# A change to a kernel

A Trainium2 kernel in raw Bass for eight cores. Each change is traced through the code before it is run; then its result is given, and at the end why.

## The inputs

From the reference program:

~~~python
kernel_name = 'mk_decoder_preln_d1_seqx_r4_030a76'
~~~

The reference program's inputs, by name, type and shape, before any split over the cores:

~~~text
x: float32 [8, 256, 256]
ctx_1024: float32 [8, 77, 256]
L0_attn_Wq: float32 [256, 256]
L0_attn_Wk: float32 [256, 256]
L0_attn_Wv: float32 [256, 256]
L0_attn_Wo: float32 [256, 256]
L0_xattn_Wq: float32 [256, 256]
L0_xattn_bq: float32 [256]
L0_xattn_Wk: float32 [256, 256]
L0_xattn_bk: float32 [256]
L0_xattn_Wv: float32 [256, 256]
L0_xattn_bv: float32 [256]
L0_xattn_Wo: float32 [256, 256]
L0_xattn_bo: float32 [256]
L0_ffn_w1: float32 [1024, 256]
L0_ffn_conv_w: float32 [1024, 1, 3]
L0_ffn_conv_b: float32 [1024]
L0_ffn_w2: float32 [256, 1024]
~~~

## The kernel

This version passes the check below. Parts that the changes do not touch are left out, as marked.

~~~python
from contextlib import ExitStack
import numpy as np
import concourse.bass as bass
from concourse import mybir
ALU = mybir.AluOpType
ACT = mybir.ActivationFunctionType
AX = mybir.AxisListType
F32 = mybir.dt.float32
BF16 = mybir.dt.bfloat16
NCORES = 8
P = 128
T, D = 256, 256
TT = T // P
DK = D // P
NH, HD = 16, 16
NS = 77
FH = 1024
NC = FH // P
ROW = 32
Q_NORM, K_NORM, INV_POS, INV_NEG = HD, HD + 1, HD + 2, HD + 3
DROWS = HD + 4
PAIRS = NH // 2
G = 4
NG = NH // G
GROUPS = TT * NG
CH = G * TT * P
L8 = P // HD
XB = G * NS
EPS = 1e-5
TINY = 1e-16
HUGE = 1e16
RMAX = 1e6
ROUND = 12582912.0
ONE_ROOT = (4, 5, 6, 7)
ACT_RELU = (0, 1)
POOL_SUMS = (0, 1, 2, 3)
IN_B = (1, 3, 5)
CONV_PAIRS = (0, 1)
SILU_ORDER = (0, 2, 3, 1)
POOL_YZ = (1,)
ACT_ZQ = 3
ZQ_ORDER = (0, 2, 3, 1)
TAPS = 3
def layer(nc, x, ctxT, wqk, wv, wo, xwq, xbqk, xwkv, xbv, xwo, xbo, w1, cw, cb, w2, ident_d, parity_d, out):
    with ExitStack() as stack:
        def sb(name, shape, dt=F32):
            return stack.enter_context(nc.sbuf_tensor(name, shape, dt))
        def ps(name, shape):
            return stack.enter_context(nc.psum_tensor(name, shape, F32))
        def sem(name):
            return stack.enter_context(nc.semaphore(name))
        ident = sb("ident", [P, P])
        parity = sb("parity", [P, 2])
        ones = sb("ones", [P, P])
        ident_b = sb("ident_b", [P, P], BF16)
        minus_half = sb("minus_half", [P, TT])
        minus_round, plus_round = sb("minus_round", [P, 1]), sb("plus_round", [P, 1])
        Wqk = sb("Wqk", [P, DK, 2 * D])
        Wv, Wo = sb("Wv", [P, DK, D]), sb("Wo", [P, DK, D])
        XWq, XWo = sb("XWq", [P, DK, D]), sb("XWo", [P, DK, D])
        XWkv = sb("XWkv", [P, DK, 2 * D])
        bqk = sb("bqk", [P, 2, DK])
        bv = sb("bv", [NS, D])
# ... lines 64 to 67 left out
        CW, CB = sb("CW", [P, NC, 3]), sb("CB", [P, NC])
        wsum, wmean, wrec = sb("wsum", [P, 2, 2]), sb("wmean", [P, 2]), sb("wrec", [P, 2])
        X = sb("X", [P, TT, D])
        XN = sb("XN", [P, TT, D])
        XNT = sb("XNT", [P, DK, T])
        NRM = sb("NRM", [P, TT, 2, NH])
        ONE_N, NOT0, INV = (sb(s, [P, TT, 2, NH]) for s in ("ONE_N", "NOT0", "INV"))
        OTHER = sb("OTHER", [P, 2, TT, NH])
        E = sb("E", [P, 3, TT, NH, ROW])
        QKT = sb("QKT", [P, NG, 2, T])
        INVT = sb("INVT", [P, NG, T])
        V = sb("V", [P, TT, NH, ROW])
        U = sb("U", [P, GROUPS, CH])
        S = sb("S", [P, GROUPS, CH])
        R1 = sb("R1", [P, GROUPS - len(ONE_ROOT), CH])
        SQ = R1[:, 0, :].rearrange("p (t s h d) -> p t s h d", t=TT, s=2, d=HD)
        OT = sb("OT", [P, TT, NG * P])
        RZ = sb("RZ", [P, TT, NH])
        Z = sb("Z", [P, TT, D])
        ZT = sb("ZT", [P, TT, DK, P])
        CT = sb("CT", [P, DK, NS])
        KX = sb("KX", [P, DK, 2, NS])
        VX = sb("VX", [NS, NH, ROW])
        X1B = sb("X1B", [P, TT, D])
        EXNT = sb("EXNT", [P, TT, DK, P])
        QX = sb("QX", [P, TT, DK, P])
        MX = sb("MX", [P, TT, NH])
        def late(first, n, form="p c -> p c", **sizes):
            place = E[:, :, :, :, :].rearrange("p s t h r -> p (s t h r)")
            return place[:, first:first + n].rearrange(form, **sizes)
        PX = R1[:, :, :].rearrange("p m c -> p (m c)")[:, 0:TT * NH * NS].rearrange("p (t h s) -> p t h s", t=TT, s=NS)
        PXT = sb("PXT", [NS, TT, NH, P])
        OX = late(0, L8 * P, "p (l t) -> p l t", l=L8)
        RX = sb("RX", [P, 2, 4, G])
        ZX = late(L8 * P, G * P, "p (j l d) -> p j l d", j=G, l=L8)
        ZXT = sb("ZXT", [P, DK, T])
        X2 = sb("X2", [P, TT, D])
        FXN = sb("FXN", [P, TT, D])
        XQT = sb("XQT", [P, DK, T], BF16)
# ... lines 107 to 109 left out
        HC = U[:, 0:3, :].rearrange("p m c -> p (m c)")[:, 0:NC * (T + 2)].rearrange("p (c t) -> p c t", c=NC)
        Y = S[:, 0:2, :].rearrange("p m c -> p (m c)").rearrange("p (c t) -> p c t", c=NC)
        HM = sb("HM", [P, TT, NC // 2])
        YZ = S[:, 2:4, :].rearrange("p m c -> p (m c)").rearrange("p (c t) -> p c t", c=NC)
        ZQ = U[:, 3, :].bitcast(BF16).rearrange("p (c t) -> p c t", c=NC)
        TAP = S[:, NG:NG + 2, :].rearrange("p m c -> p (m c)")[:, 0:TAPS * 2 * len(CONV_PAIRS) * P].rearrange("p (k c f) -> p k c f", k=TAPS, f=P)
        OUT = Z
        pA = ps("pA", [P, 4, 512])
        pB_banks = ps("pB", [P, 4, 512])
        pB = [pB_banks[:, i, :] for i in range(4)]
# ... lines 120 to 122 left out
        x_in, id_in, ctx_in, wv_in, late_in, out_done = (
            sem(s) for s in ("x_in", "id_in", "ctx_in", "wv_in", "late_in", "out_done"))
        f_step = [sem(f"f_step{tt}") for tt in range(TT)]
        wqk_in = [sem(f"wqk{k}_in") for k in range(DK)]
        wst_in = [sem(f"w{i + 1}_in") for i in range(2)]
        c_set, e_set, id_made = sem("c_set"), sem("e_set"), sem("id_made")
        w_abs, w_tot, w_mean, w_rec, w_ready = (
            sem(s) for s in ("w_abs", "w_tot", "w_mean", "w_rec", "w_ready"))
        w_scaled, w_cut = ([sem(f"{s}{i + 1}") for i in range(2)] for s in ("w_scaled", "w_cut"))
        kv_full, kv_read = sem("kv_full"), sem("kv_read")
        xT_full, xT_read, qk_full, qk_sq, qk_put, v_full, v_read = (
            sem(s) for s in ("xT_full", "xT_read", "qk_full", "qk_sq", "qk_put", "v_full", "v_read"))
        n_sum, n_put, i_put = (sem(s) for s in ("n_sum", "n_put", "i_put"))
        n_step = sem("n_step")
        eT_full, r_full, d_made, rm_made, u_made, u_x = (
            sem(s) for s in ("eT_full", "r_full", "d_made", "rm_made", "u_made", "u_x"))
        s_made, sum_made, last_sum_made, ln_made, w_made = (
            sem(s) for s in ("s_made", "sum_made", "last_sum_made", "ln_made", "w_made"))
        pv_full, ot_read, ob_full, rz_made, z_made, zT_full, zT_read, y_full = (
            sem(s) for s in ("pv_full", "ot_read", "ob_full", "rz_made", "z_made", "zT_full", "zT_read", "y_full"))
        x1b_made, exT_full, exT_read, qx_full, qx_read, sx_full, mx_made, sx_read, px_made = (
            sem(s) for s in ("x1b_made", "exT_full", "exT_read", "qx_full", "qx_read", "sx_full", "mx_made", "sx_read", "px_made"))
        pT_full, xo_full, ox_put, xb_full, rx_made, zx_made, zxT_full, yx_full, x2_made = (
            sem(s) for s in ("pT_full", "xo_full", "ox_put", "xb_full", "rx_made", "zx_made", "zxT_full", "yx_full", "x2_made"))
        am_made, iv_made, f_rounded, xq_full, xq_read, sr_full, sr_read = (
            sem(s) for s in ("am_made", "iv_made", "f_rounded", "xq_full", "xq_read", "sr_full", "sr_read"))
        edge_set, h_full, h_read, tap1, tap0, tap2, taps_made, conv_full, act_made, hm_step, hT_full, hm_made = (
            sem(s) for s in ("edge_set", "h_full", "h_read", "tap1", "tap0", "tap2", "taps_made", "conv_full", "act_made", "hm_step", "hT_full", "hm_made"))
        z_step, zr_full, zr2_full, zr_read, yz_made, yz_made_p, yz_rounded, zq_made_a, zq_made, f_full, o_made = (
            sem(s) for s in ("z_step", "zr_full", "zr2_full", "zr_read", "yz_made", "yz_made_p", "yz_rounded", "zq_made_a", "zq_made", "f_full", "o_made"))
        norms = {}
        def y_bank(tt):
            return (pA[:, 0, 0:D], pB[1][:, 0:D])[tt]
        sources = (lambda tt: X[:, tt, :], y_bank, lambda tt: pA[:, tt, 0:D])
        for s, src, dst in zip("BEF", sources, (XN, XN, FXN)):
            norms[s] = dict(src=src, dst=dst, st=sb(s + "st", [P, TT, 6]), mv=sb(s + "mv", [P, TT, 2]),
                            ve=sb(s + "ve", [P, TT]), rs=sb(s + "rs", [P, TT]), stats=sem(s + "_stats"),
                            moments=sem(s + "_moments"), vareps=sem(s + "_vareps"), rstd=sem(s + "_rstd"), xn=sem(s + "_xn"))
        x_v = x.rearrange("b (t p) d -> p (b t) d", p=P)
        out_v = out.rearrange("b (t p) d -> p (b t) d", p=P)
        def flat(ap):
            return ap.rearrange("p a b -> p (a b)")
        def dve_stats(v, s, tt):
            n = norms[s]
            v.bn_stats(n["st"][:, tt, :], n["src"](tt)).then_inc(n["stats"], 1)
        def dve_variance(v, s, tts):
            n, a, m = norms[s], tts[0], tts[-1] + 1
            v.wait_ge(n["stats"], m)
            for tt in tts:
                v.bn_aggr(n["mv"][:, tt, :], n["st"][:, tt, :]).then_inc(n["moments"], 1)
            v.wait_ge(n["moments"], m)
            v.tensor_scalar(n["ve"][:, a:m], n["mv"][:, a:m, 1], EPS, None, ALU.add).then_inc(n["vareps"], len(tts))
        def dve_moments(v, s, tts):
            for tt in tts:
                dve_stats(v, s, tt)
            dve_variance(v, s, tts)
        def pool_rstd(g, s, tts):
            n, a, m = norms[s], tts[0], tts[-1] + 1
            g.wait_ge(n["vareps"], m)
            g.tensor_tensor(n["rs"][:, a:m], n["ve"][:, a:m], minus_half[:, a:m], ALU.pow).then_inc(n["rstd"], len(tts))
        def dve_normalise(v, s, tt):
            n = norms[s]
            v.wait_ge(n["rstd"], tt + 1)
            v.tensor_scalar(n["dst"][:, tt, :], n["src"](tt), n["mv"][:, tt, 0:1], n["rs"][:, tt:tt + 1],
                            ALU.subtract, ALU.mult).then_inc(n["xn"], 1)
        def pe_transposes(pe, bank, src, tt):
            for k in range(DK):
                last = pe.transpose(bank[:, k * P:(k + 1) * P], src[:, tt, k * P:(k + 1) * P], ident[:, :])
            return last
        def pe_warm(pe, n, bank, src):
            for _ in range(n):
                pe.matmul(bank, src[:, :], src[:, :].unsqueeze(1).broadcast_to([P, 4, P]), start=True, stop=True)
        def pe_xT(pe, tt):
            pe.wait_ge(norms["B"]["xn"], tt + 1)
            pe_transposes(pe, pB[tt], XN, tt).then_inc(xT_full, 1)
        def pe_qk(pe, k):
            pe.wait_ge(wqk_in[k], 16)
            for tt in range(TT):
                pe.wait_ge(xT_read, tt + 1)
                last = pe.matmul(pB[2 + tt][:, :], XNT[:, k, tt * P:(tt + 1) * P], Wqk[:, k, :], start=(k == 0), stop=(k == DK - 1))
                if k == DK - 1:
                    last.then_inc(qk_full, 1)
        def pe_v(pe):
            for tt in range(TT):
                for k in range(DK):
                    last = pe.matmul(pB[0][:, tt * D:(tt + 1) * D], XNT[:, k, tt * P:(tt + 1) * P], Wv[:, k, :], start=(k == 0), stop=(k == DK - 1))
            last.then_inc(v_full, 1)
        CHUNKS = [("QK", 0), ("INV", 0), ("QK", 1), ("QK", 2), ("INV", 1), ("QK", 3)]
        ACT_CHUNKS = (0, 3, 5)
        DVE_CHUNKS = (1, 2, 4)
        def chunk_read(pe, n):
            which = n in DVE_CHUNKS
            pe.wait_ge(eT_read[which], (ACT_CHUNKS, DVE_CHUNKS)[which].index(n) + 1)
        def chunk_bank(n):
            return pB[1 + (n + 1) % 3]
# ... lines 218 to 234 left out
        def chunk_put(copy, n):
            what, c = CHUNKS[n]
            dst = QKT[:, c] if what == "QK" else INVT[:, 2 * c:2 * c + 2]
            return copy(dst.rearrange("p s t -> p (s t)"), chunk_bank(n)[:, :]).then_inc(eT_read[n in DVE_CHUNKS], 1)
        def group_banks(m):
            return pB_banks if m in IN_B else pA
# ... lines 241 to 259 left out
        def distances(m):
            return group_banks(m)[:, :, 0:T]
        def inverses(m):
            return group_banks(m)[:, :, T:2 * T]
# ... lines 264 to 276 left out
        def pe_ob(pe, tt):
            pe.wait_ge(ot_read, tt + 1)
            for g in range(NG):
                last = pe.transpose(pB[1 - tt][:, g * P:(g + 1) * P], OT[:, tt, g * P:(g + 1) * P], ident[:, :])
            last.then_inc(ob_full, 1)
        def pe_zT(pe, tt):
            pe.wait_ge(z_made, tt + 1)
            pe.wait_ge(*((w_mean, 1) if tt == 0 else (kv_read, 5)))
            pe_transposes(pe, pB[2 + tt][:, 0:D], Z, tt).then_inc(zT_full, 1)
        def pe_residual(pe, bank, src, tt):
            pe.matmul(bank, ident[:, :], src[:, tt, :], start=True, stop=False)
        def pe_y(pe, tt):
            pe.wait_ge(zT_read, tt + 1)
            for k in range(DK):
                last = pe.matmul(y_bank(tt), ZT[:, tt, k, :], Wo[:, k, :], start=False, stop=(k == DK - 1))
            last.then_inc(y_full, 1)
        def pe_kv(pe):
            pe.wait_ge(ctx_in, 16 * 5)
            pe.wait_ge(u_made, IN_B[-1] + 1)
            for o in range(DK):
                for k in range(DK):
                    pe.matmul(pB[3][:, o * NS:(o + 1) * NS], XWkv[:, k, o * P:(o + 1) * P], CT[:, k, :], start=(k == 0), stop=(k == DK - 1))
            for k in range(DK):
                last = pe.matmul(pB[3][0:NS, D:2 * D], CT[:, k, :], XWkv[:, k, D:2 * D], start=(k == 0), stop=(k == DK - 1))
            last.then_inc(kv_full, 1)
        def pe_wtot(pe):
            pe.wait_ge(w_abs, 4)
            pe.wait_ge(c_set, 4)
            pe.wait_ge(u_made, IN_B[-1] + 1)
            for n in range(2):
                last = pe.matmul(pB[2][:, 0:2], ones[:, :], wsum[:, n, :], start=(n == 0), stop=(n == 1))
            last.then_inc(w_tot, 1)
        def pe_exT(pe, tt):
            pe.wait_ge(norms["E"]["xn"], tt + 1)
            pe_transposes(pe, pB[2 + tt][:, 0:D], XN, tt).then_inc(exT_full, 1)
        def pe_qx(pe, tt):
            pe.wait_ge(exT_read, tt + 1)
            for o in range(DK):
                for k in range(DK):
                    last = pe.matmul(pB[2 + tt][:, D + o * P:D + (o + 1) * P], XWq[:, k, o * P:(o + 1) * P], EXNT[:, tt, k, :], start=(k == 0), stop=(k == DK - 1))
            last.then_inc(qx_full, 1)
        def pe_sx(pe, tt, b):
            pe.wait_ge(qx_read, DK * (tt + 1))
            if tt == 0:
                pe.wait_ge(x1b_made, 1)
                pe.wait_ge(kv_read, 5)
            else:
                pe.wait_ge(pT_read[b % 2], b // 2 + 1)
            rows = slice(ROW * b, ROW * (b + 1))
            for o in range(DK):
                last = pe.matmul(pA[:, b, o * 2 * NS:(o + 1) * 2 * NS], QX[rows, tt, o, :],
                                 KX[rows, o].rearrange("p e s -> p (e s)"), start=True, stop=True)
            last.then_inc(sx_full, 1)
        def pe_pT(pe, tt, b):
            pe.wait_ge(px_made, NG * tt + b + 1)
            for j in range(G):
                last = pe.transpose(pA[0:NS, b, j * P:(j + 1) * P], PX[:, tt, G * b + j, :], ident[:, :])
            last.then_inc(pT_full, 1)
        def pe_xo(pe, tt, b):
            pe.wait_ge(pT_read[b % 2], NG // 2 * tt + b // 2 + 1)
            if b == 0:
                pe.wait_ge(x1b_made, TT)
            if b == 0 and tt == 1:
                pe.wait_ge(ox_put, 2)
            for i in range(G):
                h = 8 * (i // 2) + 2 * b + i % 2
                g, j = divmod(h, G)
                bank = pB[1] if tt == 0 else pB[g // 2]
                last = pe.matmul(bank[ROW * j:ROW * (j + 1), g * P:(g + 1) * P], VX[:, h, :], PXT[:, tt, G * b + i, :], start=True, stop=True)
            last.then_inc(xo_full, 1)
        def pe_xb(pe, i):
            if i == 0:
                pe.wait_ge(ox_put, 6)
            for l in range(4):
                last = pe.transpose(pB[2 + i][:, l * P:(l + 1) * P], OX[:, 4 * i + l, :], ident[:, :])
            last.then_inc(xb_full, 1)
        def pe_zxT(pe):
            pe.wait_ge(zx_made, 2)
            pe.wait_ge(qx_read, DK * TT)
            for j in range(G):
                last = pe.transpose(pB[3 * (j // 2)][:, j % 2 * P:(j % 2 + 1) * P], ZX[:, j].rearrange("p l d -> p (l d)"), ident[:, :])
            last.then_inc(zxT_full, 1)
        def pe_yx(pe, tt):
            for k in range(DK):
                if tt == 0:
                    for read in zxT_read:
                        pe.wait_ge(read, k + 1)
                last = pe.matmul(pA[:, tt, 0:D], ZXT[:, k, tt * P:(tt + 1) * P], XWo[:, k, :], start=False, stop=(k == DK - 1))
            last.then_inc(yx_full, 1)
        def pe_xqT(pe, tt):
            pe.wait_ge(f_rounded, tt + 1)
            pe_transposes(pe, (pB[3], pB[0])[tt][:, 0:D], FXN, tt).then_inc(xq_full, 1)
        def pe_spread(pe, column, bank, full):
            for tt in range(TT):
                last = pe.matmul(bank[:, tt * P:(tt + 1) * P], column[:, tt:tt + 1].broadcast_to([P, P]), ident[:, :], start=True, stop=True)
            last.then_inc(full, 1)
        def pe_srow(pe):
            pe.wait_ge(iv_made, 1)
            pe_spread(pe, iv[:, 0], pB[1], sr_full)
        def pe_zrow(pe):
            pe.wait_ge(z_step, 2)
            pe_spread(pe, rc[:, 1], pB[1], zr_full)
            pe_spread(pe, rc[:, 1], pB[2], zr2_full)
        def pe_h(pe, i):
            if i == 0:
                pe.wait_ge(xq_read, TT)
                pe.wait_ge(w_ready, 1)
                pe.wait_ge(x2_made, TT)
            for c in (2 * i, 2 * i + 1):
                for k in range(DK):
                    last = pe.matmul(pA[:, i, (c % 2) * T:(c % 2 + 1) * T], W1[:, k, c * P:(c + 1) * P], XQT[:, k, :], start=(k == 0), stop=(k == DK - 1))
            last.then_inc(h_full, 1)
        def conv_bank(c):
            return pB[(2, 3, 0, 2)[c]][:, 0:T]
        def pe_conv(pe, c):
            i = c // 2
            pe.wait_ge(h_read, i + 1)
            if c == 3:
                pe.wait_ge(act_made, 1)
            pe.wait_ge(taps_made, TAPS)
            pe.wait_ge(edge_set, 1)
            for k in range(TAPS):
                last = pe.matmul(conv_bank(c), TAP[:, k, 2 * CONV_PAIRS.index(i) + c % 2, :], HC[:, c, k:k + T],
                                 start=(k == 0), stop=(k == TAPS - 1))
            last.then_inc(conv_full, 1)
        def pe_hT(pe, i):
            pe.wait_ge(h_read, i + 1)
            pe.wait_ge(act_made, 2 * SILU_ORDER.index(i) + 2)
            for tt in range(TT):
                for c in range(2):
                    last = pe.transpose(pA[:, i, (tt * 2 + c) * P:(tt * 2 + c + 1) * P], Y[:, 2 * i + c, tt * P:(tt + 1) * P], ident[:, :])
            last.then_inc(hT_full, 1)
        def pe_f(pe):
            pe.wait_ge(w_ready, 2)
            for i in range(NC // 2):
                if ZQ_ORDER[i] == ACT_ZQ:
                    pe.wait_ge(zq_made_a, 1)
                else:
                    pe.wait_ge(zq_made, DVE_ZQ.index(ZQ_ORDER[i]) + 1)
                chunks = (2 * ZQ_ORDER[i], 2 * ZQ_ORDER[i] + 1)
                for tt in range(TT):
                    for c in chunks:
                        last = pe.matmul((pB[3], pB[0])[tt][:, 0:D], ZQ[:, c, tt * P:(tt + 1) * P], W2[:, c, :],
# ... lines 420 to 422 left out
        def dve_sum(v, tt):
            v.wait_ge(qk_sq, tt + 1)
            v.tensor_reduce(NRM[:, tt], SQ[:, tt], AX.X, ALU.add).then_inc(n_sum, 1)
        def qk_heads(tt):
            return pB[2 + tt][:, :].rearrange("p (s h d) -> p s h d", s=2, d=HD)
        def dve_norms(v):
            v.wait_ge(n_sum, TT)
            v.tensor_scalar(ONE_N[:, :, :, :], NRM[:, :, :, :], -1.0, 1.0, ALU.mult, ALU.add).then_inc(n_step, 1)
            v.wait_ge(e_set, 3)
            for s, column in enumerate((Q_NORM, K_NORM)):
                v.tensor_scalar(E[:, s, :, :, column], NRM[:, :, s], -0.5, None, ALU.mult).then_inc(n_put, 1)
            v.wait_ge(n_step, 1)
            v.tensor_scalar(NOT0[:, :, :, :], ONE_N[:, :, :, :], TINY, None, ALU.add).then_inc(n_step, 1)
            v.tensor_scalar(OTHER[:, 0], ONE_N[:, :, 0], 0.0, HUGE, ALU.is_lt, ALU.mult).then_inc(n_step, 1)
            v.tensor_scalar(OTHER[:, 1], ONE_N[:, :, 0], 0.0, -HUGE, ALU.is_ge, ALU.mult).then_inc(n_step, 1)
            v.wait_ge(n_step, 2)
            v.reciprocal(INV[:, :, :, :], NOT0[:, :, :, :]).then_inc(n_step, 1)
            v.wait_ge(n_step, 5)
            for i, side in enumerate((ALU.max, ALU.min)):
                v.scalar_tensor_tensor(out=E[:, 0, :, :, INV_POS + i], in0=INV[:, :, 0], scalar=0.0, in1=OTHER[:, i], op0=side, op1=ALU.add).then_inc(i_put, 1)
            for i, side in enumerate((ALU.max, ALU.min)):
                v.tensor_scalar(E[:, 2, :, :, INV_POS + i], INV[:, :, 1], 0.0, None, side).then_inc(i_put, 1)
        def dve_eT(v, n):
            v.wait_ge(eT_full, n + 1)
            chunk_put(v.tensor_copy, n)
        def group_of(place, m):
            return place[:, m, :].rearrange("p (i t) -> p i t", i=G)
        def dve_recip(v, m):
            v.wait_ge(r_full, m + 1)
            v.tensor_scalar(group_of(U, m), inverses(m), RMAX, -2.0, ALU.min, ALU.mult).then_inc(rm_made, 1)
        def dve_u(v, m):
            if m in ACT_RELU:
                v.wait_ge(d_made, ACT_RELU.index(m) + 1)
                v.scalar_tensor_tensor(out=group_of(U, m), in0=inverses(m), scalar=RMAX, in1=group_of(S, m),
                                       op0=ALU.min, op1=ALU.mult).then_inc(u_made, 1)
            else:
                v.wait_ge(rm_made, m - len(ACT_RELU) + 1)
                v.scalar_tensor_tensor(out=group_of(U, m), in0=distances(m), scalar=0.0, in1=group_of(U, m),
                                       op0=ALU.min, op1=ALU.mult).then_inc(u_made, 1)
        def dve_x(v, m):
            v.wait_ge(u_made, m + 1)
            v.scalar_tensor_tensor(out=S[:, m, :], in0=U[:, m, :], scalar=1.0, in1=U[:, m, :], op0=ALU.add, op1=ALU.mult).then_inc(u_x, 1)
        def dve_kv(v):
            v.wait_ge(kv_full, 1)
            for o in range(DK):
                for e in range(2):
                    v.tensor_scalar(KX[:, o, e, :], pB[3][:, o * NS:(o + 1) * NS], bqk[:, 1, o:o + 1], parity[:, e:e + 1], ALU.add, ALU.mult).then_inc(kv_read, 1)
            v.wait_ge(c_set, 3)
            v.tensor_tensor(VX[:, :, 0:HD], pB[3][0:NS, D:2 * D].rearrange("p (h d) -> p h d", d=HD),
                            bv[:, :].rearrange("p (h d) -> p h d", d=HD), ALU.add).then_inc(kv_read, 1)
        def dve_ot(v, tt):
            v.wait_ge(pv_full, NG * (tt + 1))
            v.tensor_copy(OT[:, tt, :], pB[0][:, :]).then_inc(ot_read, 1)
        def dve_z(v, tt):
            v.wait_ge(ob_full, tt + 1)
            o = pB[1 - tt][:, :].rearrange("p (h c) -> p h c", c=ROW)
            v.reciprocal(RZ[:, tt, :], o[:, :, HD]).then_inc(rz_made, 1)
            v.wait_ge(rz_made, tt + 1)
            v.tensor_tensor(Z[:, tt, :].rearrange("p (h d) -> p h d", d=HD), o[:, :, 0:HD],
                            RZ[:, tt, :].unsqueeze(2).broadcast_to([P, NH, HD]), ALU.mult).then_inc(z_made, 1)
        def dve_x1b(v, tt):
            v.wait_ge(late_in, 16 * 6)
            v.tensor_tensor(X1B[:, tt, :], norms["E"]["src"](tt), bo[:, :], ALU.add).then_inc(x1b_made, 1)
        def dve_zT(v, tt):
            v.wait_ge(zT_full, tt + 1)
            v.tensor_copy(flat(ZT[:, tt]), pB[2 + tt][:, 0:D]).then_inc(zT_read, 1)
        def dve_exT(v, tt):
            v.wait_ge(exT_full, tt + 1)
            v.tensor_copy(flat(EXNT[:, tt]), pB[2 + tt][:, 0:D]).then_inc(exT_read, 1)
        def dve_qx(v, tt):
            v.wait_ge(qx_full, tt + 1)
            for o in range(DK):
                v.tensor_scalar(QX[:, tt, o, :], pB[2 + tt][:, D + o * P:D + (o + 1) * P], bqk[:, 0, o:o + 1], None, ALU.add).then_inc(qx_read, 1)
        def dve_max(v, tt, b):
            v.wait_ge(sx_full, NG * tt + b + 1)
            s = pA[:, b, 0:XB].rearrange("p (h s) -> p h s", s=NS)
            v.tensor_reduce(MX[:, tt, G * b:G * (b + 1)], s, AX.X, ALU.max).then_inc(mx_made, 1)
        def dve_less_max(v, tt, b):
            s = pA[:, b, 0:XB].rearrange("p (h s) -> p h s", s=NS)
            v.wait_ge(mx_made, NG * tt + b + 1)
            v.tensor_tensor(PX[:, tt, G * b:G * (b + 1), :], s, MX[:, tt, G * b:G * (b + 1)].unsqueeze(2).broadcast_to([P, G, NS]),
                            ALU.subtract).then_inc(sx_read, 1)
        def dve_softmax(v, tt):
            for b in range(NG):
                dve_max(v, tt, b)
                if b:
                    dve_less_max(v, tt, b - 1)
            dve_less_max(v, tt, NG - 1)
        def dve_pT(v, tt, b):
            v.wait_ge(pT_full, NG * tt + b + 1)
            v.tensor_copy(flat(PXT[:, tt, G * b:G * (b + 1), :]), pA[0:NS, b, :]).then_inc(pT_read[b % 2], 1)
        def dve_zx(v, i):
            v.wait_ge(xb_full, i + 1)
            o = pB[2 + i][:, :].rearrange("p (l j c) -> p l j c", l=4, j=G)
            v.reciprocal(RX[:, i], o[:, :, :, HD]).then_inc(rx_made, 1)
            v.wait_ge(rx_made, i + 1)
            v.tensor_tensor(ZX[:, :, 4 * i:4 * i + 4, :].rearrange("p j l d -> p l j d"), o[:, :, :, 0:HD],
                            RX[:, i].unsqueeze(3).broadcast_to([P, 4, G, HD]), ALU.mult).then_inc(zx_made, 1)
        def dve_zxT(v):
            v.wait_ge(zxT_full, 1)
            zxT_put(v.tensor_copy, 1)
        def dve_centre(v, tt):
            n = norms["F"]
            v.wait_ge(n["moments"], tt + 1)
            v.tensor_scalar(n["dst"][:, tt, :], n["src"](tt), n["mv"][:, tt, 0:1], None, ALU.subtract).then_inc(n["xn"], 1)
        def act_centre(a, tt):
            n = norms["F"]
            a.wait_ge(n["moments"], tt + 1)
            a.activation(n["dst"][:, tt, :], n["src"](tt), ACT.Identity, scale=-1.0, bias=n["mv"][:, tt, 0:1]).then_inc(n["xn"], 1)
        def dve_absmax(v, tt):
            v.wait_ge(norms["F"]["xn"], tt + 1)
            v.tensor_reduce(am[:, 0, tt:tt + 1], FXN[:, tt, :], AX.X, ALU.max, apply_absolute_value=True).then_inc(am_made, 1)
        def dve_centre_x(v, tt):
            n = norms["B"]
            dve_stats(v, "B", tt)
            v.wait_ge(n["stats"], tt + 1)
            v.bn_aggr(n["mv"][:, tt, :], n["st"][:, tt, :]).then_inc(n["moments"], 1)
            v.wait_ge(n["moments"], tt + 1)
            v.tensor_scalar(XN[:, tt, :], X[:, tt, :], n["mv"][:, tt, 0:1], None, ALU.subtract).then_inc(n["xn"], 1)
        def dve_vareps_x(v):
            n = norms["B"]
            v.tensor_scalar(n["ve"][:, :], n["mv"][:, :, 1], EPS, None, ALU.add).then_inc(n["vareps"], TT)
        def dve_largest(v, tt):
            n = norms["F"]
            v.wait_ge(n["rstd"], tt + 1)
            v.wait_ge(am_made, tt + 1)
            v.tensor_scalar(ac[:, 0, tt:tt + 1], am[:, 0, tt:tt + 1], n["rs"][:, tt:tt + 1], 1e-5, ALU.mult, ALU.max).then_inc(f_step[tt], 1)
        def dve_largest_recip(v, tt):
            v.wait_ge(f_step[tt], 1)
            v.reciprocal(rc[:, 0, tt:tt + 1], ac[:, 0, tt:tt + 1]).then_inc(f_step[tt], 1)
        def dve_quant_scale(v, tt):
            v.wait_ge(f_step[tt], 2)
            v.tensor_scalar(sc[:, tt:tt + 1], rc[:, 0, tt:tt + 1], norms["F"]["rs"][:, tt:tt + 1], (127.0, -127.0)[tt], ALU.mult, ALU.mult).then_inc(f_step[tt], 1)
        def dve_quant(v, tt):
            v.wait_ge(f_step[tt], 3)
            v.tensor_scalar(FXN[:, tt, :], FXN[:, tt, :], sc[:, tt:tt + 1], ROUND, ALU.mult, ALU.add).then_inc(f_rounded, 1)
        def dve_unscale(v):
            v.tensor_scalar(iv[:, 0, :], ac[:, 0, :], wmean[:, 0:1], 1.0 / 127.0, ALU.mult, ALU.mult).then_inc(iv_made, 1)
        def dve_edges(v):
            v.wait_ge(pv_full, NG)
            v.memset(HC[:, :, 0:T + 2:T + 1], 0.0).then_inc(edge_set, 1)
        def dve_h(v, i):
            v.wait_ge(h_full, i + 1)
            if i == 0:
                v.wait_ge(sr_read, 1)
            v.tensor_tensor(HC[:, 2 * i:2 * i + 2, 1:T + 1], pA[:, i, :].rearrange("p (c t) -> p c t", c=2),
                            srow[:, :].unsqueeze(1).broadcast_to([P, 2, T]), ALU.mult).then_inc(h_read, 1)
        def dve_taps(v, i):
            v.wait_ge(edge_set, 1)
            for n, c in enumerate((2 * i, 2 * i + 1)):
                v.wait_ge(tap1, 2 * DVE_PAIRS.index(i) + n + 1)
                v.scalar_tensor_tensor(out=Y[:, c, :], in0=HC[:, c, 0:T], scalar=CW[:, c, 0:1], in1=Y[:, c, :], op0=ALU.mult, op1=ALU.add).then_inc(tap0, 1)
            for n, c in enumerate((2 * i, 2 * i + 1)):
                v.wait_ge(tap0, 2 * DVE_PAIRS.index(i) + n + 1)
                v.scalar_tensor_tensor(out=Y[:, c, :], in0=HC[:, c, 2:T + 2], scalar=CW[:, c, 2:3], in1=Y[:, c, :], op0=ALU.mult, op1=ALU.add).then_inc(tap2, 1)
        def dve_hm(v, i):
            v.wait_ge(hT_full, SILU_ORDER.index(i) + 1)
            v.tensor_reduce(HM[:, :, i], pA[:, i, :].rearrange("p (t c) -> p t c", t=TT), AX.X, ALU.max, apply_absolute_value=True).then_inc(hm_step, 1)
        def dve_quant2(v):
            v.wait_ge(hm_step, NC // 2)
            v.tensor_reduce(am[:, 1, :], HM[:, :, :], AX.X, ALU.max).then_inc(hm_made, 1)
            v.wait_ge(hm_made, 1)
            v.tensor_scalar(ac[:, 1, :], am[:, 1, :], 1e-5, 1.0 / 127.0, ALU.max, ALU.mult).then_inc(z_step, 1)
            v.wait_ge(z_step, 1)
            v.reciprocal(rc[:, 1, :], ac[:, 1, :]).then_inc(z_step, 1)
            v.tensor_scalar(iv[:, 1, :], ac[:, 1, :], wmean[:, 1:2], None, ALU.mult).then_inc(z_step, 1)
        def scale_y(e, i, row, done):
            e.tensor_tensor(YZ[:, 2 * i:2 * i + 2, :], Y[:, 2 * i:2 * i + 2, :], row.unsqueeze(1).broadcast_to([P, 2, T]), ALU.mult).then_inc(done, 1)
        def dve_zq(v, i):
            if i in POOL_YZ:
                v.wait_ge(yz_made_p, POOL_YZ.index(i) + 1)
            else:
                v.wait_ge(yz_made, DVE_YZ.index(i) + 1)
            v.tensor_scalar(flat(ZQ[:, 2 * i:2 * i + 2, :]), flat(YZ[:, 2 * i:2 * i + 2, :]), ROUND, ROUND, ALU.add, ALU.subtract).then_inc(zq_made, 1)
        def dve_out(v, tt):
            v.wait_ge(f_full, tt + 1)
            v.wait_ge(x2_made, tt + 1)
            v.wait_ge(z_step, 3)
            v.scalar_tensor_tensor(out=OUT[:, tt, :], in0=(pB[3], pB[0])[tt][:, 0:D], scalar=iv[:, 1, tt:tt + 1],
                                   in1=X2[:, tt, :], op0=ALU.mult, op1=ALU.add).then_inc(o_made, 1)
        def act_wsum(a, i, n):
            a.wait_ge(wst_in[i], 16)
            a.activation(S[:, NG + 2 * i + n, :], Wst[:, i, n * FH:(n + 1) * FH], ACT.Abs, accum_out=wsum[:, n, i:i + 1]).then_inc(w_abs, 1)
        def dve_wsum(v, i, n):
            v.wait_ge(wst_in[i], 16)
            v.tensor_reduce(wsum[:, n, i:i + 1], Wst[:, i, n * FH:(n + 1) * FH], AX.X, ALU.add, apply_absolute_value=True).then_inc(w_abs, 1)
        def dve_wmean(v):
            v.wait_ge(w_tot, 1)
            v.tensor_scalar(wmean[:, :], pB[2][:, 0:2], 1.0 / (D * FH), 1e-5, ALU.mult, ALU.max).then_inc(w_mean, 1)
            v.wait_ge(w_mean, 1)
            v.reciprocal(wrec[:, :], wmean[:, :]).then_inc(w_rec, 1)
        def pool_wround(g, i):
            g.wait_ge(w_rec, 1)
            g.tensor_scalar(Wst[:, i, :], Wst[:, i, :], wrec[:, i:i + 1], ROUND, ALU.mult, ALU.add).then_inc(w_scaled[i], 1)
        def dve_wcut(v, i, n):
            v.wait_ge(w_scaled[i], 1)
            half = Wst[:, i, n * FH:(n + 1) * FH]
            v.tensor_scalar(half, half, ROUND - 1.0, ROUND + 1.0, ALU.max, ALU.min).then_inc(w_cut[i], 1)
        def pool_wput(g, i):
            g.wait_ge(w_cut[i], 2)
            dst = (W1, W2)[i][:, :, :].rearrange("p a b -> p (a b)")
            g.tensor_scalar(dst, Wst[:, i, :], 1.0, -ROUND, ALU.mult, ALU.add).then_inc(w_ready, 1)
        def act_xT(a, tt):
            a.wait_ge(xT_full, tt + 1)
            a.activation(XNT[:, :, tt * P:(tt + 1) * P], pB[tt][:, 0:D].rearrange("p (k t) -> p k t", k=DK), ACT.Copy).then_inc(xT_read, 1)
        def act_sq(a, tt):
            a.wait_ge(qk_full, tt + 1)
            a.wait_ge(norms["B"]["rstd"], TT)
            a.activation(SQ[:, tt], qk_heads(tt), ACT.Square, scale=norms["B"]["rs"][:, tt:tt + 1]).then_inc(qk_sq, 1)
        def act_qk(a, tt):
            a.activation(E[:, 0:2, tt, :, 0:HD], qk_heads(tt), ACT.Identity, scale=norms["B"]["rs"][:, tt:tt + 1]).then_inc(qk_put, 1)
        def act_v(a):
            a.wait_ge(v_full, 1)
            a.wait_ge(c_set, 2)
            for tt in range(TT):
                last = a.activation(V[:, tt, :, 0:HD], pB[0][:, tt * D:(tt + 1) * D].rearrange("p (h d) -> p h d", d=HD), ACT.Identity,
                                    scale=norms["B"]["rs"][:, tt:tt + 1])
            last.then_inc(v_read, 1)
        def act_eT(a, n):
            a.wait_ge(eT_full, n + 1)
            chunk_put(lambda dst, src: a.activation(dst, src, ACT.Copy), n)
        def act_distances(a, m):
            a.wait_ge(r_full, m + 1)
            a.activation(group_of(S, m), distances(m), ACT.Relu, scale=-2.0).then_inc(d_made, 1)
        def act_root(a, m):
            if m in ONE_ROOT:
                a.wait_ge(u_x, ONE_ROOT.index(m) + 1)
                a.activation(S[:, m, :], S[:, m, :], ACT.Sqrt).then_inc(s_made, 1)
            else:
                a.wait_ge(u_made, m + 1)
                a.activation(S[:, m, :], U[:, m, :], ACT.Sqrt)
                a.activation(R1[:, m, :], U[:, m, :], ACT.Sqrt, bias=1.0).then_inc(s_made, 1)
        def act_ln(a, m, n):
            if m in POOL_SUMS:
                a.wait_ge(sum_made, POOL_SUMS.index(m + n - 1) + 1)
            else:
                a.wait_ge(last_sum_made, DVE_SUMS.index(m + n - 1) + 1)
            bias, scale = (1.0, 2.0) if m in ONE_ROOT else (0.0, 1.0)
            a.activation(S[:, m:m + n, :], U[:, m:m + n, :], ACT.Ln, bias=bias, scale=scale).then_inc(ln_made, n)
        def act_weights(a, m, n):
            a.wait_ge(ln_made, m + n)
            a.activation(U[:, m:m + n, :], S[:, m:m + n, :], ACT.Exp, scale=-1.0 if m in ONE_ROOT else -2.0).then_inc(w_made, n)
        def act_px(a, tt, b):
            a.wait_ge(sx_read, NG * tt + b + 1)
            p = PX[:, tt, G * b:G * (b + 1), :].rearrange("p h s -> p (h s)")
            a.activation(p, p, ACT.Exp, scale=HD ** -0.5).then_inc(px_made, 1)
        def act_ot(a, tt):
            a.wait_ge(pv_full, NG * (tt + 1))
            a.activation(OT[:, tt, :], pB[0][:, :], ACT.Copy).then_inc(ot_read, 1)
        def act_pT(a, tt, b):
            a.wait_ge(pT_full, NG * tt + b + 1)
            a.activation(flat(PXT[:, tt, G * b:G * (b + 1), :]), pA[0:NS, b, :], ACT.Copy).then_inc(pT_read[b % 2], 1)
        def xo_put(copy, tt, b, bank, gs):
            dst = OX[:, :, :].rearrange("p l (b g r) -> p b g r l", b=2, g=NG)[:, b, gs, tt * L8:(tt + 1) * L8, :]
            return copy(dst, bank.rearrange("p (g r b l) -> p b g r l", g=NG, b=2, l=L8)[:, b, gs]).then_inc(ox_put, 1)
        def act_xo(a, tt):
            a.wait_ge(xo_full, NG * (tt + 1))
            for b in range(2):
                xo_put(lambda dst, src: a.activation(dst, src, ACT.Copy), tt, b, pB[1 - tt], slice(0, (NG, 2)[tt]))
        def dve_xo(v):
            v.wait_ge(xo_full, NG * TT)
            for b in range(2):
                xo_put(v.tensor_copy, 1, b, pB[1], slice(2, NG))
        def zxT_put(copy, i):
            for k in range(DK):
                dst = ZXT[:, k, :].rearrange("p (g j r) -> p j g r", g=NG, j=G)[:, 2 * i:2 * i + 2]
                src = pB[3 * i][:, 0:2 * P].rearrange("p (j b g r) -> p b j g r", j=2, b=DK, g=NG)[:, k]
                copy(dst, src).then_inc(zxT_read[i], 1)
        def act_zxT(a):
            a.wait_ge(zxT_full, 1)
            zxT_put(lambda dst, src: a.activation(dst, src, ACT.Copy), 0)
        def act_x2(a, tt):
            a.wait_ge(norms["F"]["xn"], tt + 1)
            a.activation(X2[:, tt, :], norms["F"]["src"](tt), ACT.Copy).then_inc(x2_made, 1)
        def act_xqT(a, tt):
            a.wait_ge(xq_full, tt + 1)
            a.activation(XQT[:, :, tt * P:(tt + 1) * P], (pB[3], pB[0])[tt][:, 0:D].rearrange("p (k t) -> p k t", k=DK),
                         ACT.Identity, bias=minus_round[:, :]).then_inc(xq_read, 1)
        def act_row(a, full, bank, row, read):
            a.wait_ge(full, 1)
            a.activation(row[:, :], bank[:, 0:T], ACT.Copy).then_inc(read, 1)
        def act_tap1(a, i):
            a.wait_ge(h_read, i + 1)
            for c in (2 * i, 2 * i + 1):
                a.activation(Y[:, c, :], HC[:, c, 1:T + 1], ACT.Identity, bias=CB[:, c:c + 1], scale=CW[:, c, 1:2]).then_inc(tap1, 1)
        def act_zq(a):
            i = ACT_ZQ
            a.wait_ge(yz_made, DVE_YZ.index(i) + 1)
            a.activation(YZ[:, 2 * i:2 * i + 2, :], YZ[:, 2 * i:2 * i + 2, :], ACT.Identity, bias=plus_round[:, :]).then_inc(yz_rounded, 1)
            a.wait_ge(yz_rounded, 1)
            a.activation(ZQ[:, 2 * i:2 * i + 2, :], YZ[:, 2 * i:2 * i + 2, :], ACT.Identity, bias=minus_round[:, :]).then_inc(zq_made_a, 1)
        def act_silu(a, i):
            if i in CONV_PAIRS:
                for c in (2 * i, 2 * i + 1):
                    a.wait_ge(conv_full, 2 * CONV_PAIRS.index(i) + c % 2 + 1)
                    a.activation(Y[:, c, :], conv_bank(c), ACT.Silu, bias=CB[:, c:c + 1]).then_inc(act_made, 1)
            else:
                a.wait_ge(tap2, 2 * DVE_PAIRS.index(i) + 2)
                y = flat(Y[:, 2 * i:2 * i + 2, :])
                a.activation(y, y, ACT.Silu).then_inc(act_made, 2)
        def add_roots(e, m, made):
            e.wait_ge(s_made, m + 1)
            a, b = (U, S) if m in ONE_ROOT else (S, R1)
            e.tensor_tensor(U[:, m, :], a[:, m, :], b[:, m, :], ALU.add).then_inc(made, 1)
        def pool_taps(g):
            g.wait_ge(w_made, NG + 2)
            g.wait_ge(late_in, 16 * 6)
            n = 2 * len(CONV_PAIRS)
            for k in range(TAPS):
                g.tensor_tensor(TAP[:, k], ident[:, :].unsqueeze(1).broadcast_to([P, n, P]), CW[:, 0:n, k].unsqueeze(2).broadcast_to([P, n, P]), ALU.mult).then_inc(taps_made, 1)
        def out_half(e, tt):
            e.wait_ge(o_made, tt + 1)
            e.dma_start(out_v[:, tt, :], OUT[:, tt, :]).then_inc(out_done, 16)
        block = stack.enter_context(nc.Block())
        DVE_SUMS = [m for m in range(GROUPS) if m not in POOL_SUMS]
        halves = range(TT)
        DVE_PAIRS = [i for i in range(NC // 2) if i not in CONV_PAIRS]
        DVE_YZ = [0, ACT_ZQ, 2]
        DVE_ZQ = [i for i in ZQ_ORDER if i != ACT_ZQ]
        @block.sync
# ... lines 743 to 762 left out
        def _(g):
# ... lines 764 to 767 left out
            g.wait_ge(e_set, 1)
            g.memset(E[:, 1, :, :, INV_POS:DROWS], 0.0).then_inc(e_set, 1)
            pool_rstd(g, "B", (0, 1))
            g.wait_ge(norms["B"]["xn"], TT)
            g.memset(V[:, :, :, HD:ROW], 1.0).then_inc(c_set, 1)
            g.memset(VX[:, :, HD:ROW], 1.0).then_inc(c_set, 1)
            g.memset(ones[:, :], 1.0).then_inc(c_set, 1)
            g.memset(minus_round[:, :], -ROUND).then_inc(c_set, 1)
            g.memset(plus_round[:, :], ROUND).then_inc(c_set, 1)
            g.wait_ge(id_in, 16)
            g.tensor_copy(ident_b[:, :], ident[:, :]).then_inc(id_made, 1)
            for m in POOL_SUMS:
                add_roots(g, m, sum_made)
            pool_rstd(g, "E", (0,))
            g.wait_ge(last_sum_made, len(DVE_SUMS))
            for i in range(2):
                pool_wround(g, i)
            pool_taps(g)
            pool_rstd(g, "E", (1,))
            g.wait_ge(w_cut[1], 2)
            for i in range(2):
                pool_wput(g, i)
            for tt in halves:
                pool_rstd(g, "F", (tt,))
            g.wait_ge(zr_read, 1)
            for i in POOL_YZ:
                scale_y(g, i, zrow[:, :], yz_made_p)
        @block.scalar
        def _(a):
            a.preload_act_table(ACT.Sqrt)
            for tt in halves:
                act_xT(a, tt)
            for tt in halves:
                act_sq(a, tt)
            for tt in halves:
                act_qk(a, tt)
            act_v(a)
            act_eT(a, 0)
            for n in range(2):
                act_wsum(a, 0, n)
            act_distances(a, 0)
            act_eT(a, 3)
            act_eT(a, 5)
            act_wsum(a, 1, 0)
            act_distances(a, 1)
            for m in range(NG):
                act_root(a, m)
            a.preload_act_table_set("natural_log_exp_and_others")
            for m in (0, 2):
# ... lines 817 to 823 left out
            act_weights(a, NG, 2)
            act_ln(a, NG + 2, 2)
            for m in (NG + 2, NG + 3):
                act_weights(a, m, 1)
            act_ot(a, 1)
            for bs in ((0, 1), (2, 3)):
                for b in bs:
                    act_px(a, 0, b)
                for b in bs:
                    act_pT(a, 0, b)
            act_xo(a, 0)
            for b in range(NG):
                act_px(a, 1, b)
            for b in range(1, NG, 2):
                act_pT(a, 1, b)
            act_xo(a, 1)
            act_zxT(a)
            a.preload_act_table(ACT.Silu)
            act_x2(a, 0)
            act_centre(a, 1)
            act_x2(a, 1)
            for tt in halves:
                act_xqT(a, tt)
            act_row(a, sr_full, pB[1], srow, sr_read)
            for i in DVE_PAIRS:
                act_tap1(a, i)
            for i in SILU_ORDER:
                act_silu(a, i)
            act_row(a, zr2_full, pB[2], zrow, zr_read)
            act_zq(a)
            out_half(a, 1)
        @block.vector
        def _(v):
            v.wait_ge(x_in, 16)
            for tt in halves:
                dve_centre_x(v, tt)
            dve_vareps_x(v)
            for tt in halves:
                dve_sum(v, tt)
            dve_norms(v)
            dve_eT(v, 1)
            dve_eT(v, 2)
            dve_eT(v, 4)
            dve_u(v, 0)
            dve_wsum(v, 1, 1)
            for m in range(1, GROUPS - 1):
                if m not in ACT_RELU:
                    dve_recip(v, m)
                dve_u(v, m)
            for m in ONE_ROOT[:-1]:
# ... lines 874 to 955 left out
        def _(pe):
# ... lines 957 to 999 left out
            for b in (2, 3):
                pe_xo(pe, 0, b)
            for b in range(NG):
                pe_sx(pe, 1, b)
            for b in range(NG):
                pe_pT(pe, 1, b)
            for b in range(NG):
                pe_xo(pe, 1, b)
            for i in range(2):
                pe_xb(pe, i)
            pe.wait_ge(x1b_made, TT)
            for read in pT_read:
                pe.wait_ge(read, TT * NG // 2)
            for tt in halves:
                pe_residual(pe, pA[:, tt, 0:D], X1B, tt)
            pe_zxT(pe)
            for tt in halves:
                pe_yx(pe, tt)
            pe_warm(pe, 7, pA[:, 3, :], ident_b)
            pe_xqT(pe, 0)
            pe_xqT(pe, 1)
            pe_srow(pe)
            for i in range(NC // 2):
                pe_h(pe, i)
            for c in range(3):
                pe_conv(pe, c)
            for i in SILU_ORDER[:2]:
                pe_hT(pe, i)
            pe_conv(pe, 3)
            for i in SILU_ORDER[2:]:
                pe_hT(pe, i)
            pe_warm(pe, 3, pB[3][:, :], ident_b)
            pe_zrow(pe)
            pe_warm(pe, 2, pB[3][:, :], ident_b)
            pe_f(pe)
def kernel(**inputs):
    import concourse.bacc as bacc
    from concourse.bass_utils import run_bass_kernel_spmd
    g = {k: np.asarray(v) for k, v in inputs.items()}
    feature = np.arange(P)
    shared = {
        "wqk": np.concatenate([g["L0_attn_Wq"].T, g["L0_attn_Wk"].T], 1),
        "wv": g["L0_attn_Wv"].T,
        "wo": g["L0_attn_Wo"].T,
        "xwq": g["L0_xattn_Wq"],
        "xbqk": np.stack([g["L0_xattn_bq"].reshape(DK, P).T, g["L0_xattn_bk"].reshape(DK, P).T], 1),
        "xwkv": np.concatenate([g["L0_xattn_Wk"], g["L0_xattn_Wv"]], 1),
        "xbv": g["L0_xattn_bv"],
        "xwo": g["L0_xattn_Wo"],
        "xbo": g["L0_xattn_bo"],
        "w1": g["L0_ffn_w1"].T,
        "cw": g["L0_ffn_conv_w"].reshape(NC, P, 3).transpose(1, 0, 2),
        "cb": g["L0_ffn_conv_b"].reshape(NC, P).T,
        "w2": g["L0_ffn_w2"].T,
# ... lines 1054 to 1061 left out
    args = [nc.dram_tensor(name, a.shape, mybir.dt.from_np(a.dtype), kind="ExternalInput").ap() for name, a in per_core[0].items()]
    args.append(nc.dram_tensor("out", (1, T, D), F32, kind="ExternalOutput").ap())
# ... lines 1064 to 1067 left out
~~~

## The check

Each version is built for the chip and then run in the instruction-level simulator with its race detector on. The run must end, and the outputs must be finite and agree with the reference within bounds. A version can fail by a data race, a semaphore race, a deadlock, NaN or inf, wrong values, a read of memory that it has not written, or a refusal by the build. The simulator fills memory that was never written with NaN and refuses most reads of bytes that still belong to an earlier tile.

## Change 1, to the kernel above

~~~diff
--- before.py
+++ after.py
@@ -36,7 +36,9 @@
 POOL_SUMS = (0, 1, 2, 3)
 IN_B = (1, 3, 5)
 CONV_PAIRS = (0, 1)
-SILU_ORDER = (0, 2, 3, 1)
+CONV_CHUNKS = (1, 0, 2)
+SILU_ORDER = (0, 2, 1, 3)
+POOL_CHUNK = 3
 POOL_YZ = (1,)
 ACT_ZQ = 3
 ZQ_ORDER = (0, 2, 3, 1)
@@ -146,8 +148,8 @@
             sem(s) for s in ("pT_full", "xo_full", "ox_put", "xb_full", "rx_made", "zx_made", "zxT_full", "yx_full", "x2_made"))
         am_made, iv_made, f_rounded, xq_full, xq_read, sr_full, sr_read = (
             sem(s) for s in ("am_made", "iv_made", "f_rounded", "xq_full", "xq_read", "sr_full", "sr_read"))
-        edge_set, h_full, h_read, tap1, tap0, tap2, taps_made, conv_full, act_made, hm_step, hT_full, hm_made = (
-            sem(s) for s in ("edge_set", "h_full", "h_read", "tap1", "tap0", "tap2", "taps_made", "conv_full", "act_made", "hm_step", "hT_full", "hm_made"))
+        edge_set, h_full, h_read, tap1, tap0, tap2, tap1_p, tap0_p, tap2_p, taps_made, conv_full, act_made, hm_step, hT_full, hm_made = (
+            sem(s) for s in ("edge_set", "h_full", "h_read", "tap1", "tap0", "tap2", "tap1_p", "tap0_p", "tap2_p", "taps_made", "conv_full", "act_made", "hm_step", "hT_full", "hm_made"))
         z_step, zr_full, zr2_full, zr_read, yz_made, yz_made_p, yz_rounded, zq_made_a, zq_made, f_full, o_made = (
             sem(s) for s in ("z_step", "zr_full", "zr2_full", "zr_read", "yz_made", "yz_made_p", "yz_rounded", "zq_made_a", "zq_made", "f_full", "o_made"))
         norms = {}
@@ -387,12 +389,10 @@
                     last = pe.matmul(pA[:, i, (c % 2) * T:(c % 2 + 1) * T], W1[:, k, c * P:(c + 1) * P], XQT[:, k, :], start=(k == 0), stop=(k == DK - 1))
             last.then_inc(h_full, 1)
         def conv_bank(c):
-            return pB[(2, 3, 0, 2)[c]][:, 0:T]
+            return pB[(2, 3, 0)[c]][:, 0:T]
         def pe_conv(pe, c):
             i = c // 2
             pe.wait_ge(h_read, i + 1)
-            if c == 3:
-                pe.wait_ge(act_made, 1)
             pe.wait_ge(taps_made, TAPS)
             pe.wait_ge(edge_set, 1)
             for k in range(TAPS):
@@ -701,10 +701,17 @@
         def act_row(a, full, bank, row, read):
             a.wait_ge(full, 1)
             a.activation(row[:, :], bank[:, 0:T], ACT.Copy).then_inc(read, 1)
-        def act_tap1(a, i):
+        def act_tap1(a, i, cs, made):
             a.wait_ge(h_read, i + 1)
-            for c in (2 * i, 2 * i + 1):
-                a.activation(Y[:, c, :], HC[:, c, 1:T + 1], ACT.Identity, bias=CB[:, c:c + 1], scale=CW[:, c, 1:2]).then_inc(tap1, 1)
+            for c in cs:
+                a.activation(Y[:, c, :], HC[:, c, 1:T + 1], ACT.Identity, bias=CB[:, c:c + 1], scale=CW[:, c, 1:2]).then_inc(made, 1)
+        def pool_chunk(g):
+            c = POOL_CHUNK
+            g.wait_ge(edge_set, 1)
+            g.wait_ge(tap1_p, 1)
+            g.scalar_tensor_tensor(out=Y[:, c, :], in0=HC[:, c, 0:T], scalar=CW[:, c, 0:1], in1=Y[:, c, :], op0=ALU.mult, op1=ALU.add).then_inc(tap0_p, 1)
+            g.wait_ge(tap0_p, 1)
+            g.scalar_tensor_tensor(out=Y[:, c, :], in0=HC[:, c, 2:T + 2], scalar=CW[:, c, 2:3], in1=Y[:, c, :], op0=ALU.mult, op1=ALU.add).then_inc(tap2_p, 1)
         def act_zq(a):
             i = ACT_ZQ
             a.wait_ge(yz_made, DVE_YZ.index(i) + 1)
@@ -713,9 +720,13 @@
             a.activation(ZQ[:, 2 * i:2 * i + 2, :], YZ[:, 2 * i:2 * i + 2, :], ACT.Identity, bias=minus_round[:, :]).then_inc(zq_made_a, 1)
         def act_silu(a, i):
             if i in CONV_PAIRS:
-                for c in (2 * i, 2 * i + 1):
-                    a.wait_ge(conv_full, 2 * CONV_PAIRS.index(i) + c % 2 + 1)
-                    a.activation(Y[:, c, :], conv_bank(c), ACT.Silu, bias=CB[:, c:c + 1]).then_inc(act_made, 1)
+                for c in (2 * i + 1, 2 * i):
+                    if c == POOL_CHUNK:
+                        a.wait_ge(tap2_p, 1)
+                        a.activation(Y[:, c, :], Y[:, c, :], ACT.Silu).then_inc(act_made, 1)
+                    else:
+                        a.wait_ge(conv_full, CONV_CHUNKS.index(c) + 1)
+                        a.activation(Y[:, c, :], conv_bank(c), ACT.Silu, bias=CB[:, c:c + 1]).then_inc(act_made, 1)
             else:
                 a.wait_ge(tap2, 2 * DVE_PAIRS.index(i) + 2)
                 y = flat(Y[:, 2 * i:2 * i + 2, :])
@@ -789,6 +800,7 @@
                 pool_wput(g, i)
             for tt in halves:
                 pool_rstd(g, "F", (tt,))
+            pool_chunk(g)
             g.wait_ge(zr_read, 1)
             for i in POOL_YZ:
                 scale_y(g, i, zrow[:, :], yz_made_p)
@@ -845,8 +857,9 @@
             for tt in halves:
                 act_xqT(a, tt)
             act_row(a, sr_full, pB[1], srow, sr_read)
+            act_tap1(a, POOL_CHUNK // 2, (POOL_CHUNK,), tap1_p)
             for i in DVE_PAIRS:
-                act_tap1(a, i)
+                act_tap1(a, i, (2 * i, 2 * i + 1), tap1)
             for i in SILU_ORDER:
                 act_silu(a, i)
             act_row(a, zr2_full, pB[2], zrow, zr_read)
@@ -1021,12 +1034,9 @@
             pe_srow(pe)
             for i in range(NC // 2):
                 pe_h(pe, i)
-            for c in range(3):
+            for c in CONV_CHUNKS:
                 pe_conv(pe, c)
-            for i in SILU_ORDER[:2]:
-                pe_hT(pe, i)
-            pe_conv(pe, 3)
-            for i in SILU_ORDER[2:]:
+            for i in SILU_ORDER:
                 pe_hT(pe, i)
             pe_warm(pe, 3, pB[3][:, :], ident_b)
             pe_zrow(pe)
~~~

### Trace

1. The hunks, in order.
 - Constants: `CONV_CHUNKS = (1, 0, 2)` and `POOL_CHUNK = 3` are new; `SILU_ORDER` becomes `(0, 2, 1, 3)`.
 - Semaphores `tap1_p`, `tap0_p` and `tap2_p` are added.
 - `conv_bank` loses its entry for chunk 3; `pe_conv` loses its `act_made` wait.
 - `act_tap1` gets arguments for chunks and semaphore. `pool_chunk` is new, touching `Y[:, 3]`, `HC[:, 3]` and `CW`.
 - `act_silu` visits the odd chunk first, with a branch for chunk 3.
 - Pool calls `pool_chunk` after the F `pool_rstd` pair. ACT runs the chunk 3 tap before those of `DVE_PAIRS`.
 - PE runs three convolutions, then four `pe_hT`.

2. Convolution counts. PE issues chunks 1, 0, 2, each adding 1 to `conv_full`. Matmuls complete in program order by the Trainium skill's TensorE page, so values 1, 2, 3 mean chunks 1, 0, 2. ACT for pair 0 visits c=1 with `CONV_CHUNKS.index(1) + 1` = 1, then c=0 with 2. For pair 1 it visits c=3 through `tap2_p`, then c=2 with 3. Each wait names the right chunk.

3. Was the removed `act_made` wait protecting something still present? It guarded reuse of `pB[2]` by chunk 3 after chunk 0. The banks are now `pB[2]`, `pB[3]`, `pB[0]` for chunks 0, 1, 2: one use each, so the reuse is gone. Earlier users: `pe_xqT` filled `pB[3]` and `pB[0]`, which ACT read before `xq_read`, and `pe_h` at i=0 waits for `xq_read` at TT. `pB[2]` was read by `dve_zx`, whose `zx_made` count of 2 `pe_zxT` awaits. Moving chunk 1 ahead of chunk 0 meets free banks.

4. Later writers of those banks. `pe_warm(pe, 3, pB[3][:, :], ident_b)` follows every `pe_hT`. The last one, i=3, waits for `act_made` 2*3+2 = 8, after ACT has read all three convolution banks. `pe_zrow` writes `pB[2]` later still. Closed by that count.

5. `act_made` by pair: pair 0 adds 1+1 to reach 2; pair 2 adds 2 to reach 4; pair 1 adds 1+1 to reach 6; pair 3 adds 2 to reach 8. `pe_hT` waits for `2 * SILU_ORDER.index(i) + 2`: 2, 4, 6, 8 for i = 0, 2, 1, 3, and PE iterates the same tuple. `dve_hm` uses `SILU_ORDER.index(i) + 1`, so its threshold follows the new order wherever it is called. The order of its calls is in left-out lines.

6. Chunk 3 on ACT. `act_tap1(a, POOL_CHUNK // 2, (POOL_CHUNK,), tap1_p)` waits for `h_read` 2, after DVE wrote `HC[:, 2:4, 1:T+1]`. It writes `Y[:, 3, :]` with `HC[:, 3, 1:257]` times the middle tap, plus `CB`. All 256 elements are written. `tap1` is not incremented here, so pairs 2 and 3 still bring it to 1..4, as `dve_taps` expects.

7. Are older bytes under `Y[:, 3]` in use? Y spans `S[:, 0:2]`; chunk 3 is elements 768 to 1023 of S group 0. `act_weights` read that group on the same ACT queue. Its result went through `w_made` into the attention and every later stage before `h_read`. Pool and DVE uses of the group precede `ln_made`. The new write comes earlier than the old silu write, but still after `h_read` 2. No live reader remains.

8. Chunk 3 on Pool. `g.wait_ge(edge_set, 1)` covers columns 0 and 257 of HC. `g.wait_ge(tap1_p, 1)` covers Y, and since ACT waited for `h_read` 2 before that increment, HC too. The first instruction reads `HC[:, 3, 0:256]`, the second `HC[:, 3, 2:258]`; HC rows hold T+2 = 258. `CW` was awaited on this queue by `late_in` 96 in `pool_taps`. Between the two instructions stands `g.wait_ge(tap0_p, 1)`, so the read of Y after Pool's write is ordered on completion, as the Trainium skill's GPSIMD page requires for different cores.

9. Pool to ACT: `a.wait_ge(tap2_p, 1)` precedes the in-place Silu on `Y[:, 3]`. CB was already added by tap1, and the branch applies no bias, so it enters once. The sum is taps 0, 1, 2 over positions t, t+1, t+2, matching `HC[:, c, k:k + T]` in `pe_conv`. Rounding differs by fp32 order only, as for pairs 2 and 3.

10. Next readers of `Y[:, 3]`: `pe_hT(1)` at `act_made` 6, then Pool's `scale_y(g, 1, ...)` after `zr_read`. ACT increments `zr_read` after its Silu work, because `zr2_full` needs `z_step`, which needs all four `hm_step`. Ordered.

11. Is there a wait cycle? Pool reaches `pool_chunk` after `w_ready` 2 and both F rstd values, which feed `dve_largest`, the quantisation and hence `h_full`; none needs chunk 3. ACT waits for `h_read` 2, then 3, then 4, all from DVE after `pe_h`. PE's convolutions need `h_read`, `taps_made` and `edge_set`. `pe_hT(1)` needs `tap2_p`, which needs `edge_set` and `tap1_p`. DVE's call sequence is partly left out; its taps of pairs 2 and 3 do not depend on chunk 3. No printed line forms a cycle.

12. Legality. Both Pool operands and the output are SBUF fp32 of shape [128, 256], starting at partition 0; `CW[:, 3, 0:1]` is a [128, 1] scalar. No PSUM operand reaches Pool. The Trainium skill does not say whether `scalar_tensor_tensor` runs on GpSimd. The printed Pool code uses `tensor_tensor`, `tensor_scalar`, `memset` and `tensor_copy`. This is the main residual doubt, an H if it fails. The three new semaphores bring the visible total to roughly 130.

13. Smaller checks. TAP still holds four chunk slots; `2 * CONV_PAIRS.index(1) + 0` = 2 for chunk 2, and slot 3 is merely unread. `conv_bank(3)` is never called, because `act_silu` branches first. The three-tap product reads rely on `taps_made` 3, as before. Identity and Silu come after the Silu table preload, as the other taps do.

14. Weighing: ordering, counts, banks and arithmetic all close. The riskiest new access is Pool's second in-place read of `Y[:, 3, :]`, closed by `g.wait_ge(tap0_p, 1)`, with ACT's read closed by `a.wait_ge(tap2_p, 1)`. The doubt left is the builder's acceptance of the Pool instruction. The forecast is a pass.

Verdict before the run: it passes the check (chance of passing: 76 in 100).

### Result

The version was refused by the build.

~~~text
ValueError: I-124: Engine Pool is invalid for TensorScalarPtr instruction. Must be DVE. A scalar_tensor_tensor runs only on the Vector engine (DVE), and the compiler refuses the program. Use nc.vector.scalar_tensor_tensor
  line 1074, in kernel: layer(nc, *args)
  line 773, in layer: @block.gpsimd
  line 803, in _: pool_chunk(g)
  line 712, in pool_chunk: g.scalar_tensor_tensor(out=Y[:, c, :], in0=HC[:, c, 0:T], scalar=CW[:, c, 0:1], in1=Y[:, c, :], op0=ALU.mult, op1=ALU.add).then_inc(tap0_p, 1)
~~~

## Trying a fix

Step 12 named this doubt. I-124 refuses Pool `scalar_tensor_tensor` at line 712, reached from line 803; its sibling after `g.wait_ge(tap0_p, 1)` has the same fault. Pool must keep chunk 3, so each tap becomes a `tensor_tensor` product in `YZ[:, 2:4, :]`, unused until `scale_y`, and an ordered add.

~~~diff
--- before.py
+++ after.py
@@ -710,7 +710,10 @@
             g.wait_ge(edge_set, 1)
             g.wait_ge(tap1_p, 1)
-            g.scalar_tensor_tensor(out=Y[:, c, :], in0=HC[:, c, 0:T], scalar=CW[:, c, 0:1], in1=Y[:, c, :], op0=ALU.mult, op1=ALU.add).then_inc(tap0_p, 1)
-            g.wait_ge(tap0_p, 1)
-            g.scalar_tensor_tensor(out=Y[:, c, :], in0=HC[:, c, 2:T + 2], scalar=CW[:, c, 2:3], in1=Y[:, c, :], op0=ALU.mult, op1=ALU.add).then_inc(tap2_p, 1)
+            for n, k in enumerate((0, 2)):
+                g.tensor_tensor(YZ[:, 2 + n, :], HC[:, c, k:k + T], CW[:, c, k:k + 1].broadcast_to([P, T]), ALU.mult).then_inc(tap0_p, 1)
+            g.wait_ge(tap0_p, 2)
+            g.tensor_tensor(Y[:, c, :], YZ[:, 2, :], Y[:, c, :], ALU.add).then_inc(tap0_p, 1)
+            g.wait_ge(tap0_p, 3)
+            g.tensor_tensor(Y[:, c, :], YZ[:, 3, :], Y[:, c, :], ALU.add).then_inc(tap2_p, 1)
         def act_zq(a):
             i = ACT_ZQ
~~~

All four instructions are `tensor_tensor`, which this Pool block already builds. Counts 2 and 3 of `tap0_p` order products and adds; `tap2_p` still reaches 1 after the last. The scratch lies in S group 2, whose weights are counted in `w_made` before `pool_taps`, and `scale_y` rewrites it only after `zr_read`. The risk is a left-out user of those bytes, or a second fault hidden by the refusal, such as the reordered `dve_hm` calls. A pass is likely. Chance of passing: 84 in 100.

The patched version passed the check.

The run confirms that Pool accepts the split and that its order and values hold in the simulator; the patched version was not run on a chip. It cures the fault and keeps chunk 3 on Pool. "unused until `scale_y`" is too wide: `YZ[:, 2:4, :]` lies in `S` group 2, which attention used earlier. The first add waits for both products, although it reads only the first. No run tested that wait alone.

## Why change 1 failed

The rule comes from the message: a `scalar_tensor_tensor` is for the Vector engine only, whatever its operands, shapes and waits. Before the change PE convolved chunk 3 in `pe_conv`, and the printed multiply-adds of `dve_taps` were issued on `v`, so Pool never met the rule. The refused call is the first in `pool_chunk`; the rule covers the second as well.

On a chip. The build refuses this version, so no program exists and nothing reaches a chip.

The trace in hindsight. The miss lies in the weighing of steps 12 and 14. Step 12 named the builder's acceptance of the Pool instruction as the main residual doubt, and step 14 then forecast a pass. Operand memory and shape were checked, but engine support was left open and discounted.

The printed code shows a hint: every earlier `scalar_tensor_tensor` is issued as `v.`, while the printed Pool work uses `tensor_tensor`, `tensor_scalar`, `memset` and `tensor_copy`. That pattern proves no ban; the message's rule does. Someone who knew the rule could have decided the case from the new `g.` call alone.

Step 8 traced the order of two calls that the builder does not accept. Its waits on `edge_set` and `tap1_p` stand in the patched version, where they cover the reads of `HC` and `Y`. The counts of `conv_full` and `act_made` in steps 2 and 5 hold.

To carry over. When a change moves a multiply-add to the Pool queue, check that the instruction itself is allowed on that engine before tracing its waits: the builder refuses `scalar_tensor_tensor` there, while `tensor_scalar` and `tensor_tensor` were accepted in the passing version.
